# Row-max path of the attention scores: hi/lo split moved ahead of the transpose, one shared staging tile, row loads moved to the Activation queue, and the SP output/residual step moved by one group

A Trainium2 kernel in raw Bass, reviewed for correctness before it was run.

## The reference

~~~python
import numpy as np
import jax
import jax.numpy as jnp
def _softmax(x, axis=-1):
    return jax.nn.softmax(x, axis=axis)
def _gelu(x):
    return jax.nn.gelu(x, approximate=True)
def _silu(x):
    return jax.nn.silu(x)
def _sigmoid(x):
    return jax.nn.sigmoid(x)
def _layernorm(x, axis=-1, eps=1e-05):
    m = jnp.mean(x, axis=axis, keepdims=True)
    v = jnp.var(x, axis=axis, keepdims=True)
    return (x - m) / jnp.sqrt(v + eps)
def _scatter_add(tgt, idx, src, axis=0):
    return tgt.at[idx].add(src)
def _segment_sum(src, seg, n):
    return jax.ops.segment_sum(src, seg, n)
kernel_name = 'mk_prb_d1_jaxref_r8_948615'
def setup_inputs(seed: int=0):
    np.random.seed(seed)
    _w = jnp.asarray
    def _L0_attn_setup():
        import jax, jax.numpy as jnp
        import numpy as np
        D_MODEL = 128
        N_HEADS = 16
        HEAD_DIM = D_MODEL // N_HEADS
        def _rope(x):
            B = x.shape[0]
            half = HEAD_DIM // 2
            theta = 1.0 / 10000.0 ** (jnp.arange(0, HEAD_DIM, 2, dtype=jnp.float32) / HEAD_DIM)
            pos = jnp.arange(B, dtype=jnp.float32)
            ang = pos[:, None] * theta[None, :]
            ang2 = jnp.concatenate([ang, ang], axis=-1)
            cos = jnp.cos(ang2)[:, None, None, :]
            sin = jnp.sin(ang2)[:, None, None, :]
            neg_half = jnp.concatenate([x[..., :half], -x[..., half:]], axis=-1)
            return x * cos + neg_half * sin
        key = jax.random.key(seed)
        k_x, k_q, k_k, k_v = jax.random.split(key, 4)
        B, S = (4, 256)
        scale = 1.0 / np.sqrt(D_MODEL)
        x = jax.random.normal(k_x, (B, S, D_MODEL), dtype=jnp.float32)
        Wq = jax.random.normal(k_q, (D_MODEL, D_MODEL), dtype=jnp.float32) * scale
        Wk = jax.random.normal(k_k, (D_MODEL, D_MODEL), dtype=jnp.float32) * scale
        Wv = jax.random.normal(k_v, (D_MODEL, D_MODEL), dtype=jnp.float32) * scale
        return {'x': x, 'Wq': Wq, 'Wk': Wk, 'Wv': Wv}
    _L0_attn_in = _L0_attn_setup()
    def _L0_ffn_setup():
        import jax, jax.numpy as jnp
        import numpy as np
        HIDDEN = 128
        MOE_INTER = 64
        SHARED_INTER = 256
        N_EXPERTS = 32
        TOP_K = 6
        N_GROUP = 8
        TOPK_GROUP = 4
        ROUTED_SCALE = 2.5
        def _relu2(x):
            return jnp.square(jax.nn.relu(x))
        def _router(x, gate_w, e_bias):
            T = x.shape[0]
            logits = x.astype(jnp.float32) @ gate_w.astype(jnp.float32).T
            scores = jax.nn.sigmoid(logits)
            sc = scores + e_bias[None, :]
            g = sc.reshape(T, N_GROUP, N_EXPERTS // N_GROUP)
            group_scores = jax.lax.top_k(g, 2)[0].sum(-1)
            group_idx = jax.lax.top_k(group_scores, TOPK_GROUP)[1]
            group_mask = jnp.zeros_like(group_scores).at[jnp.arange(T)[:, None], group_idx].set(1.0)
            score_mask = jnp.repeat(group_mask, N_EXPERTS // N_GROUP, axis=1)
            masked = jnp.where(score_mask > 0, sc, 0.0)
            topk_idx = jax.lax.stop_gradient(jax.lax.top_k(masked, TOP_K)[1])
            topk_w = jnp.take_along_axis(scores, topk_idx, axis=1)
            topk_w = topk_w / (topk_w.sum(-1, keepdims=True) + 1e-20)
            topk_w = topk_w * ROUTED_SCALE
            return (topk_idx, topk_w)
        if __name__ == '__main__':
            out = reference(**setup_inputs())
            print(out.shape, out.dtype)
        key = jax.random.key(seed)
        ks = jax.random.split(key, 6)
        s = 0.02
        return {'hidden_states': jax.random.normal(ks[0], (2, 128, HIDDEN), jnp.float32), 'gate_w': jax.random.normal(ks[1], (N_EXPERTS, HIDDEN), jnp.float32) * s, 'e_bias': jnp.zeros((N_EXPERTS,), jnp.float32), 'up_w': jax.random.normal(ks[2], (N_EXPERTS, MOE_INTER, HIDDEN), jnp.float32) * s, 'down_w': jax.random.normal(ks[3], (N_EXPERTS, HIDDEN, MOE_INTER), jnp.float32) * s, 'shared_up_w': jax.random.normal(ks[4], (SHARED_INTER, HIDDEN), jnp.float32) * s, 'shared_down_w': jax.random.normal(ks[5], (HIDDEN, SHARED_INTER), jnp.float32) * s}
    _L0_ffn_in = _L0_ffn_setup()
    _d = {'L0_attn_x': _L0_attn_in['x'], 'L0_attn_Wq': _L0_attn_in['Wq'], 'L0_attn_Wk': _L0_attn_in['Wk'], 'L0_attn_Wv': _L0_attn_in['Wv'], 'L0_ffn_gate_w': _L0_ffn_in['gate_w'], 'L0_ffn_e_bias': _L0_ffn_in['e_bias'], 'L0_ffn_up_w': _L0_ffn_in['up_w'], 'L0_ffn_down_w': _L0_ffn_in['down_w'], 'L0_ffn_shared_up_w': _L0_ffn_in['shared_up_w'], 'L0_ffn_shared_down_w': _L0_ffn_in['shared_down_w']}
    _x0 = _d['L0_attn_x']
    _d['L0_attn_x'] = jax.random.normal(jax.random.fold_in(jax.random.key(seed), 1), (8, 512, 128), dtype=_x0.dtype)
    del _x0
    return _d
def reference(L0_attn_x, L0_attn_Wq, L0_attn_Wk, L0_attn_Wv, L0_ffn_gate_w, L0_ffn_e_bias, L0_ffn_up_w, L0_ffn_down_w, L0_ffn_shared_up_w, L0_ffn_shared_down_w):
    def _L0_attn_ref(x, Wq, Wk, Wv):
        import jax, jax.numpy as jnp
        import numpy as np
        D_MODEL = 128
        N_HEADS = 16
        HEAD_DIM = D_MODEL // N_HEADS
        def _rope(x):
            B = x.shape[0]
            half = HEAD_DIM // 2
            theta = 1.0 / 10000.0 ** (jnp.arange(0, HEAD_DIM, 2, dtype=jnp.float32) / HEAD_DIM)
            pos = jnp.arange(B, dtype=jnp.float32)
            ang = pos[:, None] * theta[None, :]
            ang2 = jnp.concatenate([ang, ang], axis=-1)
            cos = jnp.cos(ang2)[:, None, None, :]
            sin = jnp.sin(ang2)[:, None, None, :]
            neg_half = jnp.concatenate([x[..., :half], -x[..., half:]], axis=-1)
            return x * cos + neg_half * sin
        B, S, D = x.shape
        q = (x @ Wq.T).reshape(B, S, N_HEADS, HEAD_DIM)
        k = (x @ Wk.T).reshape(B, S, N_HEADS, HEAD_DIM)
        v = (x @ Wv.T).reshape(B, S, N_HEADS, HEAD_DIM)
        q = _rope(q)
        k = _rope(k)
        q = q.transpose(0, 2, 1, 3)
        k = k.transpose(0, 2, 1, 3)
        v = v.transpose(0, 2, 1, 3)
        scores = jnp.einsum('bhqd,bhkd->bhqk', q, k) / np.sqrt(HEAD_DIM)
        weights = jax.nn.softmax(scores, axis=-1)
        out = jnp.einsum('bhqk,bhkd->bhqd', weights, v)
        return out.transpose(0, 2, 1, 3).reshape(B, S, D)
    def _L0_ffn_ref(hidden_states, gate_w, e_bias, up_w, down_w, shared_up_w, shared_down_w):
        import jax, jax.numpy as jnp
        import numpy as np
        HIDDEN = 128
        MOE_INTER = 64
        SHARED_INTER = 256
        N_EXPERTS = 32
        TOP_K = 6
        N_GROUP = 8
        TOPK_GROUP = 4
        ROUTED_SCALE = 2.5
        def _relu2(x):
            return jnp.square(jax.nn.relu(x))
        def _router(x, gate_w, e_bias):
            T = x.shape[0]
            logits = x.astype(jnp.float32) @ gate_w.astype(jnp.float32).T
            scores = jax.nn.sigmoid(logits)
            sc = scores + e_bias[None, :]
            g = sc.reshape(T, N_GROUP, N_EXPERTS // N_GROUP)
            group_scores = jax.lax.top_k(g, 2)[0].sum(-1)
            group_idx = jax.lax.top_k(group_scores, TOPK_GROUP)[1]
            group_mask = jnp.zeros_like(group_scores).at[jnp.arange(T)[:, None], group_idx].set(1.0)
            score_mask = jnp.repeat(group_mask, N_EXPERTS // N_GROUP, axis=1)
            masked = jnp.where(score_mask > 0, sc, 0.0)
            topk_idx = jax.lax.stop_gradient(jax.lax.top_k(masked, TOP_K)[1])
            topk_w = jnp.take_along_axis(scores, topk_idx, axis=1)
            topk_w = topk_w / (topk_w.sum(-1, keepdims=True) + 1e-20)
            topk_w = topk_w * ROUTED_SCALE
            return (topk_idx, topk_w)
        if __name__ == '__main__':
            out = reference(**setup_inputs())
            print(out.shape, out.dtype)
        B, S, H = hidden_states.shape
        x = hidden_states.reshape(-1, H)
        T = x.shape[0]
        topk_idx, topk_w = _router(x, gate_w, e_bias)
        combine = jnp.zeros((T, N_EXPERTS), topk_w.dtype).at[jnp.arange(T)[:, None], topk_idx].add(topk_w)
        h = _relu2(jnp.einsum('th,eih->tei', x, up_w))
        h = h * combine[:, :, None]
        moe_out = jnp.einsum('tei,ehi->th', h, down_w)
        shared = _relu2(x @ shared_up_w.T) @ shared_down_w.T
        return (moe_out + shared).reshape(B, S, H)
    x = L0_attn_x
    xn = _layernorm(x, axis=-1)
    x = x + _L0_attn_ref(xn, L0_attn_Wq, L0_attn_Wk, L0_attn_Wv) + _L0_ffn_ref(xn, L0_ffn_gate_w, L0_ffn_e_bias, L0_ffn_up_w, L0_ffn_down_w, L0_ffn_shared_up_w, L0_ffn_shared_down_w)
    return x
_drawn_inputs = setup_inputs
def setup_inputs(seed=0):
    import zlib
    import numpy as np
    out = dict(_drawn_inputs(seed))
    spreads = {'L0_ffn_e_bias': (0.0, 0.766)}
    factors = {'L0_ffn_gate_w': 7.839,
     'L0_ffn_up_w': 6.144,
     'L0_ffn_down_w': 5.59,
     'L0_ffn_shared_up_w': 3.086,
     'L0_ffn_shared_down_w': 2.8}
    for name, (base, spread) in spreads.items():
        noise = np.random.default_rng([zlib.crc32(name.encode()), seed]).standard_normal(out[name].shape)
        drawn = base * np.exp(spread * noise) if base else spread * noise
        out[name] = jnp.asarray(drawn.astype(out[name].dtype))
    for name, factor in factors.items():
        out[name] = (out[name] * factor).astype(out[name].dtype)
    return out
~~~

## The kernel before

This version passed the check below.

Parts that the change does not touch are left out, as marked.

~~~python
from contextlib import ExitStack
import concourse.bass as bass
import numpy as np
from concourse import mybir
F32 = mybir.dt.float32
F32R = mybir.dt.float32r
ALU = mybir.AluOpType
ACT = mybir.ActivationFunctionType
AXX = mybir.AxisListType.X
P = 128
B, T, D = 8, 512, 128
TT = T // P
NT = B * TT
H, HD = 16, 8
QUAD = 4
NQ = H // QUAD
NE, EI = 32, 64
SI = 256
NG, GE = 8, 4
TOPG, TOPK = 4, 6
ROUTED_SCALE = 2.5
SLICES = NE * EI // P
EPS = P // EI
NSH = SI // P
PARTS = 3
VW = 32
LOW, MARK = -3.0e38, 3.0e38
EPS_LN = 1e-5
TWO_ONES = np.array([0x3F803F80], np.uint32).view(np.float32)[0]
UNITS = B * SLICES
STEPS = B * NQ
COPIES = 4
ROWS = COPIES * HD
SC_ROWS = ROWS + 1
ST_ROWS = ROWS + 3
SIDE = 64
TILES = TT * QUAD
GATES = 4
RING = 2
RELUS = 4
STORES = 8
LOADS = 4
MAXES = 4
LAG = 2
AHEAD = 12
FIRST_AHEAD = 8
SC_HEAD = (1, 0, 3, 2)
SC_AT = {}
def place_scores():
    at = TILES + FIRST_AHEAD
    for u in range(UNITS):
        due = min(TILES * (u // TT + 1) + AHEAD + (u % TT + 1) * QUAD, TILES * STEPS)
        left = max(0, due - at)
        if u < TT:
            left = min(left, QUAD + 1)
        for h in range(QUAD):
# ... lines 57 to 59 left out
            left -= n
    assert at == TILES * STEPS
place_scores()
def build(nc, x, wqT, wkT, wvT, gateT, e_bias, upT, down, shared_upT, shared_down, rope, ident_d,
          expert_rows, head_rows, out):
    ctx = ExitStack()
    with ctx:
        def sb(name, shape, dt=F32):
            return ctx.enter_context(nc.sbuf_tensor(name, shape, dt))
        def sem(name):
            return ctx.enter_context(nc.semaphore(name))
        q_dram = nc.dram_tensor("q_stack", (H, COPIES, HD, B * T), F32).ap()
        k_dram = nc.dram_tensor("k_stack", (H, COPIES, HD, B * T), F32).ap()
        gate_dram = nc.dram_tensor("gate_rows", (B * NE, T), F32).ap()
# ... lines 74 to 78 left out
        fac = sb("fac", [P, 2 * B])
        ident = sb("ident", [P, P])
        gate_at = sb("gate_at", [P, RING, GATES, T])
        x_in = gate_at[:].rearrange("p r g t -> p (r g t)").rearrange("p (n d) -> p n d", d=D)
        stats = sb("stats", [P, NT, 6]); mv = sb("mv", [P, NT, 2])
        ln = sb("ln", [P, 4, NT])
        qk32 = sb("qk32", [P, 2, B * T])
        stacks = sb("stacks", [P, NQ, 2, 2, T], F32R)
        qk_parts = sb("qk_parts", [P, 2, 2, T], F32R)
        x_res = sb("x_res", [P, TT, D])
# ... lines 89 to 93 left out
        g = sb("g", [P, 2, T])
        sh = sb("sh", [P, NSH, T])
        gates = sb("gates", [P, TT, NE])
        gT = sb("gT", [NE, T])
        att_sb = sb("att_sb", [P, T])
        rec = sb("rec", [P, TT * QUAD])
        att_y = sb("att_y", [P, TT, NQ, QUAD * HD])
        y = sb("y", [P, 2, T])
        nmax = sb("nmax", [P, 2, TILES])
        m_parts = sb("m_parts", [TILES, 2, 2, P], F32R)
        sig = sb("sig", [P, NT, NE])
        sc = sb("sc", [P, TT, NE]); tmp = sb("tmp", [P, TT, NE])
        pair = sb("pair", [P, 6, TT, NG])
        gsc = sb("gsc", [P, TT, NG + TOPG]); gtop = sb("gtop", [P, TT, 8])
        gmark = sb("gmark", [P, TT, NG + TOPG])
        msk = sb("msk", [P, TT, NE + 2]); etop = sb("etop", [P, TT, 8]); emark = sb("emark", [P, TT, NE + 2])
        wsum = sb("wsum", [P, 2, TT])
        bank = [ctx.enter_context(nc.psum_tensor(n, [P, 512], F32))
                for n in ("sc0", "sc1", "st0", "st1", "pv", "upb", "tr", "acc")]
        qk_b = (bank[4], bank[7])
        sc_b, st_b, pv_b, up_b, tr_b, acc_b = bank[0:2], bank[2:4], bank[4], bank[5], bank[6], bank[7]
        x_ld = [sem(f"x_ld{i}") for i in range(B)]
        w_ld = sem("w_ld"); w2_ld = sem("w2_ld"); x_res_ld = sem("x_res_ld")
        st_ld = [sem(f"st_ld{j}") for j in range(NQ)]
        m_ld = [sem(f"m_ld{j}") for j in range(NQ)]
        gate_ld = [sem(f"gate_ld{i}") for i in range(RING)]
        stored = sem("stored"); gate_stored = sem("gate_stored"); y_stored = sem("y_stored")
        set_ready = sem("set_ready")
        link = sem("link"); var_ready = sem("var_ready"); std_ready = sem("std_ready"); inv_ready = sem("inv_ready")
        xn_ready = sem("xn_ready"); xn_pool = sem("xn_pool"); xnT_psum = sem("xnT_psum"); xnT_ready = sem("xnT_ready")
        logit_ready = sem("logit_ready"); sig_ready = sem("sig_ready")
        route_step = sem("route_step"); gates_ready = sem("gates_ready"); gT_ready = sem("gT_ready")
        proj_ready = sem("proj_ready"); qk32_ready = sem("qk32_ready")
        hi_ready = sem("hi_ready"); lo_ready = sem("lo_ready")
        s_done = sem("s_done"); s_read = sem("s_read")
        m_turned = sem("m_turned"); m_hi = sem("m_hi"); m_lo = sem("m_lo")
        t_done = sem("t_done"); probs_ready = sem("probs_ready")
        pv_done = sem("pv_done"); att_ready = sem("att_ready"); att_turned = sem("att_turned")
        rec_ready = sem("rec_ready"); atty_ready = sem("atty_ready")
        v_done = sem("v_done"); v_ready = sem("v_ready")
        gate_turned = sem("gate_turned")
        up_done = sem("up_done"); relu_ready = sem("relu_ready")
        gated_ready = sem("gated_ready"); g_ready = sem("g_ready")
        sh_done = sem("sh_done"); sh_relu = sem("sh_relu"); sh_ready = sem("sh_ready")
        down_done = sem("down_done"); shdown_done = sem("shdown_done")
        sum_ready = sem("sum_ready"); y_ready = sem("y_ready")
        V_UNIT, SH_UNIT, GATE_UNIT = 3, (7, 11), 12
        MAX_KT, ATT_KT = 1, 2
        SHDOWN_UNIT = (4, 5)
        SQUARE_UNIT = (8, 13)
        SPLIT_UNIT = (5, 6, 7, 8)
        SUM_UNIT, Y_UNIT = 2, 4
        DVE_LN, POOL_LN = (0, 1, 4, 5), (2, 3, 6, 7)
        LN_GROUPS = (slice(0, TT), slice(TT, NT // 2), slice(NT // 2, NT))
        LOGITS = {0: 0, 1: 1, 2: 1, 3: 1, 4: 2, 5: 2, 6: 2, 7: 2}
        SIG_TILES = LN_GROUPS
        NW1 = 6
        ROUTE_AT = (0, 2, 5, 7, 9, 11, 13, 15, 18, 20)
        ROUTE_PIECES, ROUTE_STEPS = len(ROUTE_AT) - 1, ROUTE_AT[-1]
        PRELUDE = [("x", 0), ("q", 0), ("k", 0), ("logits", 0), ("x", 1), ("q", 1), ("k", 1), ("std", 2), ("sig", 0),
# ... lines 154 to 158 left out
        FIRST_SCORE = 12
        ROUTE_FROM = 2
# ... lines 161 to 163 left out
        def max_column(i):
            side, pr, qt = head_at(i)
            return side * (2 * TT) + pr * TT + qt
        def wait(eng, semaphore, count):
            if count > 0:
                eng.wait_ge(semaphore, count)
        block = ctx.enter_context(nc.Block())
        @block.sync
        def _(sp):
            def load_x(i):
                sp.dma_start(x_in[:, i * TT:(i + 1) * TT, :],
                             x[i * T:(i + 1) * T, :].rearrange("(t p) d -> p t d", p=P)).then_inc(x_ld[i], 16)
            def store_parts(b):
                t_at = slice(b * T, (b + 1) * T)
                for w, dram, copies in ((0, q_dram, ((0, 1), (2, 3))), (1, k_dram, ((0, 2), (1, 3)))):
                    for part, ready in ((0, hi_ready), (1, lo_ready)):
                        sp.wait_ge(ready, b * 2 + w + 1)
                        for c in copies[part]:
                            sp.dma_start(dram[:, c, :, t_at], qk_parts[:, w, part, :].bitcast(F32)
                                         ).then_inc(stored, 16)
            def load_stack(b, j):
                t_at = slice(b * T, (b + 1) * T)
                sp.wait_ge(stored, (b + 1) * (STORES * 16))
                for w, dram in ((0, q_dram), (1, k_dram)):
                    rows = dram[j * QUAD:(j + 1) * QUAD, :, :, t_at].rearrange("(r e) c d t -> e (c d) r t", e=2)
                    for e in range(2):
                        sp.dma_start(stacks[e * SIDE:e * SIDE + ROWS, j, w, :, :].bitcast(F32), rows[e]
                                     ).then_inc(st_ld[j], 16)
            def load_max(s):
                sp.wait_ge(m_lo, s + 1)
                wait(sp, t_done, (s - NQ + 1) * TILES)
                for e in range(2):
                    for part in range(2):
                        row = e * SIDE + SC_ROWS + part
                        sp.dma_start(stacks[row:row + 1, s % NQ, 0, :, :].rearrange("o r (q t) -> o (r q) t", t=P)
                                     .bitcast(F32),
                                     m_parts[e * 2 * TT:(e + 1) * 2 * TT, s % 2, part, :].bitcast(F32)
                                     ).then_inc(m_ld[s % NQ], 16)
            def store_gates(b):
                sp.wait_ge(gT_ready, b + 1)
                sp.dma_start(gate_dram[b * NE:(b + 1) * NE, :], gT[:]).then_inc(gate_stored, 16)
            def load_gates(group):
                b, j = group // NQ, group % NQ
                if j == 0:
                    sp.wait_ge(gate_stored, (b + 1) * 16)
                wait(sp, g_ready, (group - RING + 1) * GATES)
                for e in range(EPS):
                    sp.dma_start(gate_at[e * EI:(e + 1) * EI, group % RING, :, :],
                                 gate_dram[b * NE:(b + 1) * NE, :].rearrange("(j n e) t -> j e n t", n=GATES, e=EPS)[j, e]
                                 .partition_broadcast(EI)).then_inc(gate_ld[group % RING], 16)
            def load_residual(b):
                wait(sp, sum_ready, b)
                sp.dma_start(x_res[:], x[b * T:(b + 1) * T, :].rearrange("(t p) d -> p t d", p=P)
                             ).then_inc(x_res_ld, 16)
            def store_y(b):
                sp.wait_ge(y_ready, b + 1)
                sp.dma_start(out[b * T:(b + 1) * T, :].rearrange("(t p) d -> p t d", p=P),
                             y[:, 1, :].rearrange("p (t d) -> p t d", d=D)).then_inc(y_stored, 16)
            load_x(0)
            for dst, src in ((ident, ident_d), (wq, wqT), (wk, wkT), (fac, rope), (gate, gateT)):
                sp.dma_start(dst[:], src).then_inc(w_ld, 16)
            sp.dma_start(ebias[:], e_bias.partition_broadcast(P)).then_inc(w_ld, 16)
            for i in range(1, B):
                load_x(i)
            sp.dma_start(wv[:], wvT).then_inc(w2_ld, 16)
            sp.dma_start(sup[:], shared_upT).then_inc(w2_ld, 16)
            store_parts(0)
            load_stack(0, 0)
            load_stack(0, 1)
            sp.dma_start(up[:], upT).then_inc(w2_ld, 16)
            sp.dma_start(sdn[:], shared_down.rearrange("(n p) d -> p n d", p=P)).then_inc(w2_ld, 16)
            sp.dma_start(dn[:], down.rearrange("(n p) d -> p n d", p=P)).then_inc(w2_ld, 16)
            load_stack(0, 2)
            load_stack(0, 3)
            load_residual(0)
            store_gates(0)
            sp.wait_ge(xn_ready, len(DVE_LN))
            sp.wait_ge(xn_pool, len(POOL_LN))
            load_gates(0)
            load_max(0)
            store_parts(1)
            for s in range(STEPS):
                b, j = s // NQ, s % NQ
                if s + 1 < STEPS:
                    if j == NQ - 1:
                        store_gates(b + 1)
                    load_gates(s + 1)
                    load_max(s + 1)
                if j == 0 and b:
                    store_y(b - 1)
                    load_residual(b)
                if j == 2 and b + 2 < B:
                    store_parts(b + 2)
                if b + 1 < B:
                    sp.wait_ge(t_done, (s + 1) * TILES)
                    load_stack(b + 1, j)
            store_y(B - 1)
            sp.wait_ge(y_stored, B * 16)
        @block.gpsimd
        def _(pool):
            def set_rows(quads):
                for e in range(2):
                    at = slice(e * SIDE + ROWS, (e + 1) * SIDE)
                    for w in range(2):
                        last = nc.gpsimd.memset(stacks[at, quads, w].bitcast(F32), float(w))
                last.then_inc(set_ready, 1)
            def set_v(i, count):
# ... lines 271 to 273 left out
            def split(b, k):
                w, part = k // 2, k % 2
                src = qk32[:, w, b * T:(b + 1) * T]
                if part == 0:
                    pool.wait_ge(qk32_ready, (b - 1) * 2 + w + 1)
                    pool.wait_ge(stored, b * (STORES * 16))
                    nc.gpsimd.tensor_copy(qk_parts[:, w, 0, :], src).then_inc(hi_ready, 1)
                else:
                    pool.wait_ge(hi_ready, b * 2 + w + 1)
                    nc.gpsimd.tensor_tensor(qk_parts[:, w, 1, :], src, qk_parts[:, w, 0, :].bitcast(F32),
                                            ALU.subtract).then_inc(lo_ready, 1)
            def square(b, i):
                pool.wait_ge(sh_relu, b * NSH + i + 1)
                nc.gpsimd.tensor_tensor(sh[:, i, :], sh[:, i, :], sh[:, i, :], ALU.mult).then_inc(sh_ready, 1)
            def gating(u):
# ... lines 289 to 292 left out
                nc.gpsimd.tensor_tensor(gated[:, u % 2, :], gate_at[:, group % RING, u % GATES, :],
                                        relu[:, u % RELUS, :], ALU.mult).then_inc(gated_ready, 1)
                wait(pool, down_done, u - 1)
                pool.wait_ge(gated_ready, u + 1)
                nc.gpsimd.tensor_tensor(g[:, u % 2, :], gated[:, u % 2, :], relu[:, u % RELUS, :],
                                        ALU.mult).then_inc(g_ready, 1)
            def finish(b):
                pool.wait_ge(sum_ready, b + 1)
                pool.wait_ge(atty_ready, (b + 1) * NQ)
                wait(pool, y_stored, b * 16)
                nc.gpsimd.tensor_tensor(y[:, 1, :], y[:, 0, :], att_y[:].rearrange("p t j c -> p (t j c)"),
                                        ALU.add).then_inc(y_ready, 1)
# ... lines 305 to 308 left out
            for i in POOL_LN:
                pool.wait_ge(inv_ready, 1 if i < B // 2 else 2)
                for t in range(i * TT, (i + 1) * TT):
                    last = nc.gpsimd.tensor_scalar(xn[:, t, :], x_in[:, t, :], mv[:, t, 0:1], ln[:, 1, t:t + 1],
# ... lines 313 to 333 left out
        def _(act):
            def std(i):
                act.wait_ge(var_ready, i + 1)
                nc.scalar.activation(ln[:, 1, LN_GROUPS[i]], ln[:, 0, LN_GROUPS[i]], ACT.Sqrt).then_inc(std_ready, 1)
            def rotate(i, w):
                act.wait_ge(proj_ready, i * 2 + w + 1)
                scale = fac[:, i * 2 + w:i * 2 + w + 1]
                if i == 0:
                    nc.scalar.activation(qk_parts[:, w, 0, :], qk_b[w][:], ACT.Copy, scale=scale
                                         ).then_inc(hi_ready, 1)
                else:
                    nc.scalar.activation(qk32[:, w, i * T:(i + 1) * T], qk_b[w][:], ACT.Copy, scale=scale
                                         ).then_inc(qk32_ready, 1)
            def router_scores(i):
                act.wait_ge(logit_ready, (1, B // 2, B)[i])
                tiles = SIG_TILES[i]
                n = tiles.stop - tiles.start
# ... lines 351 to 354 left out
            def v_out(b):
                act.wait_ge(v_done, b + 1)
                if b < 2:
                    act.wait_ge(set_ready, (3, 6)[b])
                wait(act, pv_done, (b - 1) * SLICES)
                src = (tr_b if b else up_b)[:]
                nc.scalar.activation(v_aug[:, b % 2, :, :, 0:HD],
                                     src.rearrange("p (t h d) -> p t h d", t=TT, h=H),
                                     ACT.Copy).then_inc(v_ready, 1)
            def shared_relu(b, i):
                act.wait_ge(sh_done, b * NSH + i + 1)
                wait(act, shdown_done, (b - 1) * NSH + i + 1)
                nc.scalar.activation(sh[:, i, :], (tr_b if b else up_b)[:], ACT.Relu).then_inc(sh_relu, 1)
            def max_high(s):
                act.wait_ge(m_turned, s + 1)
                if s >= 2:
                    act.wait_ge(m_ld[(s - 2) % NQ], ((s - 2) // NQ + 1) * (MAXES * 16))
                nc.scalar.activation(m_parts[:, s % 2, 0, :], tr_b[0:TILES, 0:P], ACT.Copy).then_inc(m_hi, 1)
            def gate_out(b):
                act.wait_ge(gate_turned, b + 1)
                wait(act, gate_stored, b * 16)
                nc.scalar.activation(gT[:, :], tr_b[0:NE, :], ACT.Copy).then_inc(gT_ready, 1)
            def exponent(u, h):
                act.wait_ge(t_done, u * QUAD + h + 1)
                if h == 0:
                    wait(act, pv_done, u - 1)
                nc.scalar.activation(probs[:, u % 2, h, :], st_b[h % 2][:], ACT.Exp).then_inc(probs_ready, 1)
            def relu_out(u):
                act.wait_ge(up_done, u + 1)
                wait(act, g_ready, u - RELUS + 1)
                nc.scalar.activation(relu[:, u % RELUS, :], up_b[:], ACT.Relu).then_inc(relu_ready, 1)
            def att_evac(q):
                act.wait_ge(pv_done, (q + 1) * TT)
                wait(act, att_turned, q)
                nc.scalar.activation(att_sb[:], pv_b[:], ACT.Copy).then_inc(att_ready, 1)
            std(0)
            act.wait_ge(w_ld, NW1 * 16)
            for kind, i in PRELUDE:
                if kind == "x":
                    act.wait_ge(xnT_psum, i + 1)
                    nc.scalar.activation(xnT[:, i * T:(i + 1) * T], bank[5 + i % 2][:], ACT.Copy
                                         ).then_inc(xnT_ready, 1)
                elif kind in ("q", "k"):
                    rotate(i, "qk".index(kind))
                    if kind == "k" and i == 0:
                        std(1)
                elif kind == "std":
                    std(i)
                elif kind == "sig":
                    router_scores(i)
                elif kind == "gate":
                    gate_out(0)
                elif kind == "v":
                    v_out(0)
                elif kind == "shared":
                    shared_relu(0, i)
            max_high(0)
            for u in range(UNITS):
                b, n, kt, q = u // SLICES, u % SLICES, u % TT, u // TT
                exponent(u, 0)
                exponent(u, 1)
                if u:
                    relu_out(u - 1)
                exponent(u, 2)
                exponent(u, 3)
                if kt == 0 and q:
                    att_evac(q - 1)
                if kt == MAX_KT and q + 1 < STEPS:
                    max_high(q + 1)
                if b + 1 < B:
                    if n == V_UNIT:
                        v_out(b + 1)
                    if n in SH_UNIT:
                        shared_relu(b + 1, SH_UNIT.index(n))
                    if n == GATE_UNIT:
                        gate_out(b + 1)
            relu_out(UNITS - 1)
            att_evac(STEPS - 1)
        @block.vector
        def _(dve):
            done = [0]
            def then(ins):
                done[0] += 1
                ins.then_inc(link, 1)
                dve.wait_ge(link, done[0])
            def stats_of(tiles):
                for t in range(tiles.start, tiles.stop):
                    if t % TT == 0:
                        dve.wait_ge(x_ld[t // TT], 16)
                    last = nc.vector.bn_stats(stats[:, t, :], x_in[:, t, :])
                then(last)
# ... lines 446 to 449 left out
            def invert(i):
                tiles = LN_GROUPS[i]
                dve.wait_ge(std_ready, i + 1)
                l4 = [ln[:, k, tiles] for k in range(4)]
                then(nc.vector.reciprocal(l4[2], l4[1]))
# ... lines 455 to 463 left out
            def first_low(w):
                dve.wait_ge(hi_ready, w + 1)
                nc.vector.scalar_tensor_tensor(qk_parts[:, w, 1, :], qk_b[w][:], fac[:, w:w + 1],
                                               qk_parts[:, w, 0, :].bitcast(F32), ALU.mult, ALU.subtract
                                               ).then_inc(lo_ready, 1)
            def route(b, piece):
                count = [ROUTE_AT[piece]]
                def then(ins):
                    count[0] += 1
                    ins.then_inc(route_step, 1)
                    dve.wait_ge(route_step, b * ROUTE_STEPS + count[0])
                tiles = slice(b * TT, (b + 1) * TT)
                e4 = sc[:].rearrange("p t (g e) -> p t g e", e=GE)
                pr = lambda n: pair[:, n, :, :]
                if piece == 0:
                    dve.wait_ge(sig_ready, LOGITS[b] + 1)
                    then(nc.vector.tensor_tensor(sc[:], sig[:, tiles, :],
                                                 ebias[:, :].unsqueeze(1).to_broadcast([P, TT, NE]), ALU.add))
# ... lines 482 to 521 left out
                elif piece == 8:
                    then(nc.vector.reciprocal(wsum[:, 0, :], wsum[:, 1, :]))
                    then(nc.vector.tensor_scalar(wsum[:, 1, :], wsum[:, 0, :], ROUTED_SCALE, None, ALU.mult))
                    wait(dve, gate_turned, b)
                    nc.vector.tensor_tensor(gates[:], tmp[:],
                                            wsum[:, 1, :].unsqueeze(2).to_broadcast([P, TT, NE]), ALU.mult
                                            ).then_inc(gates_ready, 1)
                assert count[0] == ROUTE_AT[piece + 1]
            def row_max(tile):
                s, i = tile // TILES, tile % TILES
                dve.wait_ge(s_done, tile + 1)
                if i == 0:
                    wait(dve, m_turned, s - 1)
                at = max_column(i)
                nc.vector.tensor_reduce(out=nmax[:, s % 2, at:at + 1], in_=sc_b[i % 2][:],
                                        op=ALU.max, axis=AXX, negate=True).then_inc(s_read, 1)
            def max_low(s):
                dve.wait_ge(m_hi, s + 1)
                nc.vector.tensor_tensor(m_parts[:, s % 2, 1, :], tr_b[0:TILES, 0:P],
                                        m_parts[:, s % 2, 0, :].bitcast(F32), ALU.subtract).then_inc(m_lo, 1)
            def att_out(q):
                j = q % NQ
                dve.wait_ge(att_turned, q + 1)
                if j == 0:
                    wait(dve, y_ready, q // NQ)
                a4 = tr_b[:].rearrange("p (n c) -> p n c", c=VW)
                nc.vector.reciprocal(rec[:].unsqueeze(2), a4[:, :, HD:HD + 1]).then_inc(rec_ready, 1)
                dve.wait_ge(rec_ready, q + 1)
                nc.vector.tensor_tensor(att_y[:, :, j, :].rearrange("p t (h d) -> p t h d", d=HD),
                                        a4[:, :, 0:HD].rearrange("p (t h) d -> p t h d", h=QUAD),
                                        rec[:].rearrange("p (t h) -> p t h", h=QUAD).unsqueeze(3)
                                        .to_broadcast([P, TT, QUAD, HD]), ALU.mult).then_inc(atty_ready, 1)
            def add_residual(b):
                dve.wait_ge(x_res_ld, (b + 1) * 16)
                dve.wait_ge(down_done, (b + 1) * SLICES)
                wait(dve, y_ready, b)
                nc.vector.tensor_tensor(y[:, 0, :], acc_b[:], x_res[:].rearrange("p t d -> p (t d)"),
                                        ALU.add).then_inc(sum_ready, 1)
# ... lines 560 to 572 left out
            then(invert(2))
            nc.vector.sem_inc(inv_ready, 1)
            for i in DVE_LN[2:]:
                normalise(i)
            for i in range(TILES):
                row_max(i)
                if ROUTE_FROM <= i < ROUTE_FROM + ROUTE_PIECES:
                    route(0, i - ROUTE_FROM)
            for i in range(FIRST_AHEAD):
                row_max(TILES + i)
                if i == 2:
                    max_low(0)
            for u in range(UNITS):
                b, n, kt, q = u // SLICES, u % SLICES, u % TT, u // TT
                for h in range(QUAD):
                    if kt == (MAX_KT + 1) % TT and h == 0 and q + 1 < STEPS:
                        max_low(q + 1)
                    if n == SUM_UNIT and h == 0 and b:
                        add_residual(b - 1)
                    if kt == ATT_KT + 1 and h == 0 and q:
                        att_out(q - 1)
                    for tile in SC_AT[u, h]:
                        row_max(tile)
                    if h == 1 and 1 <= n <= ROUTE_PIECES and b + 1 < B:
                        route(b + 1, n - 1)
            att_out(STEPS - 1)
            add_residual(B - 1)
        @block.tensor
        def _(pe):
            def transpose_x(i):
                if i in DVE_LN:
                    pe.wait_ge(xn_ready, DVE_LN.index(i) + 1)
                else:
                    pe.wait_ge(xn_pool, POOL_LN.index(i) + 1)
                if i >= 2:
                    pe.wait_ge(xnT_ready, i - 1)
                for t in range(TT):
                    last = nc.tensor.transpose(bank[5 + i % 2][:, t * P:(t + 1) * P], xn[:, i * TT + t, :], ident[:])
                last.then_inc(xnT_psum, 1)
            def project(i, w):
# ... lines 613 to 619 left out
            def logits(b):
                pe.wait_ge(xnT_ready, b + 1)
                for t in range(b * TT, (b + 1) * TT):
                    at = t % (NT // 2) * NE
                    m = nc.tensor.matmul(st_b[t // (NT // 2)][:, at:at + NE], xnT[:, t * P:(t + 1) * P], gate[:],
                                         start=True, stop=True)
                m.then_inc(logit_ready, 1)
            def make_v(b):
                for t in range(TT):
                    m = nc.tensor.matmul((tr_b if b else up_b)[:, t * P:(t + 1) * P],
                                         xnT[:, b * T + t * P:b * T + (t + 1) * P], wv[:], start=True, stop=True)
                m.then_inc(v_done, 1)
            def shared_up(b, i):
                nc.tensor.matmul((tr_b if b else up_b)[:], sup[:, i * P:(i + 1) * P], xnT[:, b * T:(b + 1) * T],
                                 start=True, stop=True).then_inc(sh_done, 1)
            def gate_transpose(b):
                pe.wait_ge(gates_ready, b + 1)
                for t in range(TT):
                    m = nc.tensor.transpose(tr_b[0:NE, t * P:(t + 1) * P], gates[:, t, :], ident[:])
                m.then_inc(gate_turned, 1)
            def max_transpose(s):
                pe.wait_ge(s_read, (s + 1) * TILES)
                nc.tensor.transpose(tr_b[0:TILES, 0:P], nmax[:, s % 2, :], ident[:]).then_inc(m_turned, 1)
            def att_transpose(q):
                pe.wait_ge(att_ready, q + 1)
                for t in range(TT):
                    m = nc.tensor.transpose(tr_b[:, t * P:(t + 1) * P], att_sb[:, t * P:(t + 1) * P], ident[:])
                m.then_inc(att_turned, 1)
            def score(tile):
                s, i = tile // TILES, tile % TILES
                side, pr, qt = head_at(i)
                rows = slice(side * SIDE, side * SIDE + SC_ROWS)
                if i == 0:
                    pe.wait_ge(st_ld[s % NQ], (s // NQ + 1) * (LOADS * 16))
                    if s in (0, 2):
                        pe.wait_ge(set_ready, (1, 4)[s // 2])
                wait(pe, s_read, tile - 1)
                nc.tensor.matmul(sc_b[i % 2][:], stacks[rows, s % NQ, 0, pr, qt * P:(qt + 1) * P],
                                 stacks[rows, s % NQ, 1, pr, :], start=True, stop=True).then_inc(s_done, 1)
            def weights_product(u, h):
                j, kt = u // TT % NQ, u % TT
                side, pr = h % 2, h // 2
                rows = slice(side * SIDE, side * SIDE + ST_ROWS)
                if kt == 0 and h == 0:
                    pe.wait_ge(m_ld[j], (u // SLICES + 1) * (MAXES * 16))
                wait(pe, probs_ready, u * QUAD + h - 1)
                nc.tensor.matmul(st_b[h % 2][:], stacks[rows, j, 1, pr, kt * P:(kt + 1) * P],
                                 stacks[rows, j, 0, pr, :], start=True, stop=True).then_inc(t_done, 1)
            def pv(u):
                b, j, kt = u // SLICES, u // TT % NQ, u % TT
# ... lines 670 to 672 left out
                if kt == 0:
                    wait(pe, att_ready, u // TT)
                for h in range(QUAD):
                    m = nc.tensor.matmul(pv_b[h * VW:(h + 1) * VW, :], v_aug[:, b % 2, kt, j * QUAD + h, :],
                                         probs[:, u % 2, h, :], start=kt == 0, stop=kt == TT - 1)
                m.then_inc(pv_done, 1)
            def down_slice(src, weights, first, end):
                for t in range(TT):
                    m = nc.tensor.matmul(acc_b[:, t * P:(t + 1) * P], src[:, t * P:(t + 1) * P], weights,
                                         start=first and t == 0, stop=end, skip_group_check=True)
                return m
            def expert_down(u):
                b, n = u // SLICES, u % SLICES
                pe.wait_ge(g_ready, u + 1)
                if n == 0:
                    wait(pe, sum_ready, b)
                down_slice(g[:, u % 2, :], dn[:, n, :], n == 0, n == SLICES - 1).then_inc(down_done, 1)
            def shared_down(b, i):
                pe.wait_ge(sh_ready, b * NSH + i + 1)
                down_slice(sh[:, i, :], sdn[:, i, :], False, False).then_inc(shdown_done, 1)
            def expert_up(u):
                b, n = u // SLICES, u % SLICES
                wait(pe, relu_ready, u)
                nc.tensor.matmul(up_b[:], up[:, n * P:(n + 1) * P], xnT[:, b * T:(b + 1) * T],
                                 start=True, stop=True).then_inc(up_done, 1)
# ... lines 698 to 721 left out
            rest = work[FIRST_SCORE:]
            for i in range(TILES):
                score(i)
                for kind, n in rest[i * len(rest) // TILES:(i + 1) * len(rest) // TILES]:
                    prelude(kind, n)
            pe.wait_ge(gT_ready, 1)
            max_transpose(0)
            for i in range(FIRST_AHEAD):
                score(TILES + i)
            pe.wait_ge(qk32_ready, 2 * (B - 1))
            pe.wait_ge(sig_ready, len(SIG_TILES))
            pe.wait_ge(w2_ld, 5 * 16)
            pe.wait_ge(sh_relu, NSH)
            for u in range(UNITS):
                b, n, kt, q = u // SLICES, u % SLICES, u % TT, u // TT
                for h in range(QUAD):
                    weights_product(u, h)
                    for tile in SC_AT[u, h]:
                        score(tile)
                    if h == 1 and u:
                        pv(u - 1)
                if kt == MAX_KT and q + 1 < STEPS:
                    if q == 0:
                        pe.wait_ge(m_lo, 1)
                    elif n == 1 or b + 1 == B:
                        wait(pe, atty_ready, q - 1)
                    elif n == 5:
                        pe.wait_ge(v_ready, b + 2)
                    elif n == 9:
                        pe.wait_ge(sh_relu, (b + 1) * NSH + 1)
                    else:
                        pe.wait_ge(gT_ready, b + 2)
                    max_transpose(q + 1)
                if kt == ATT_KT and q:
                    if q < STEPS - 1:
                        pe.wait_ge(m_lo, q + 2)
                    else:
                        pe.wait_ge(atty_ready, q - 1)
                    att_transpose(q - 1)
                if b + 1 < B:
                    if n == V_UNIT:
                        wait(pe, atty_ready, q)
                        if b == 0:
                            pe.wait_ge(m_lo, 2)
                        make_v(b + 1)
                    if n in SH_UNIT:
                        pe.wait_ge(atty_ready, q)
                        shared_up(b + 1, SH_UNIT.index(n))
                    if n == GATE_UNIT:
                        pe.wait_ge(sh_relu, (b + 2) * NSH)
                        gate_transpose(b + 1)
                if n in SHDOWN_UNIT:
                    shared_down(b, SHDOWN_UNIT.index(n))
# ... lines 775 to 778 left out
            for u in range(UNITS - LAG, UNITS):
                expert_down(u)
            pe.wait_ge(atty_ready, STEPS - 1)
            att_transpose(STEPS - 1)
def kernel(L0_attn_x, L0_attn_Wq, L0_attn_Wk, L0_attn_Wv, L0_ffn_gate_w, L0_ffn_e_bias, L0_ffn_up_w,
           L0_ffn_down_w, L0_ffn_shared_up_w, L0_ffn_shared_down_w):
# ... lines 785 to 791 left out
    rope = np.tile(np.stack([turn / np.sqrt(HD), turn], axis=1).reshape(2 * B, HD).T, (H, 1)).astype(np.float32)
# ... lines 793 to 795 left out
    arrays = {
# ... lines 797 to 808 left out
        "expert_rows": np.tile(np.eye(NE, dtype=np.float32), (PARTS, 1)),
        "head_rows": np.repeat(np.tile(np.eye(QUAD, dtype=np.float32), (PARTS, 1)), T // 2, axis=1) * TWO_ONES,
    }
    nc = bacc.Bacc("TRN2", target_bir_lowering=False, num_devices=1)
    args = [nc.dram_tensor(f"in_{n}", a.shape, mybir.dt.from_np(a.dtype), kind="ExternalInput").ap()
            for n, a in arrays.items()]
    out = nc.dram_tensor("out", (B * T, D), F32, kind="ExternalOutput").ap()
# ... lines 816 to 819 left out
~~~

## The change

The negated row maxima are split into a float32r high part and a low remainder on VectorE while still in column form. One 32-column transpose then carries both parts, ScalarE copies the result out of PSUM once, and ScalarE itself starts two DMAs of two rows each, in place of four single-row DMAs queued on SP. This removes the ACT-to-DVE round trip through `tr_b`, shortens the path from the last row maximum to the weights product, and takes the max loads off the busy SP queue. `CUT_SLOT` sets where in the VectorE stream the split is issued.

~~~diff
--- before.py
+++ after.py
@@ -39,9 +39,9 @@
 RING = 2
 RELUS = 4
 STORES = 8
 LOADS = 4
-MAXES = 4
+MAXES = 2
 LAG = 2
 AHEAD = 12
 FIRST_AHEAD = 8
 SC_HEAD = (1, 0, 3, 2)
@@ -99,9 +99,10 @@
         rec = sb("rec", [P, TT * QUAD])
         att_y = sb("att_y", [P, TT, NQ, QUAD * HD])
         y = sb("y", [P, 2, T])
         nmax = sb("nmax", [P, 2, TILES])
-        m_parts = sb("m_parts", [TILES, 2, 2, P], F32R)
+        n_parts = sb("n_parts", [P, 2, 2, 2 * TT], F32R)
+        m_parts = sb("m_parts", [2 * TILES, P], F32R)
         sig = sb("sig", [P, NT, NE])
         sc = sb("sc", [P, TT, NE]); tmp = sb("tmp", [P, TT, NE])
         pair = sb("pair", [P, 6, TT, NG])
         gsc = sb("gsc", [P, TT, NG + TOPG]); gtop = sb("gtop", [P, TT, 8])
@@ -125,9 +126,9 @@
         route_step = sem("route_step"); gates_ready = sem("gates_ready"); gT_ready = sem("gT_ready")
         proj_ready = sem("proj_ready"); qk32_ready = sem("qk32_ready")
         hi_ready = sem("hi_ready"); lo_ready = sem("lo_ready")
         s_done = sem("s_done"); s_read = sem("s_read")
-        m_turned = sem("m_turned"); m_hi = sem("m_hi"); m_lo = sem("m_lo")
+        n_hi = sem("n_hi"); n_lo = sem("n_lo"); m_turned = sem("m_turned"); m_ready = sem("m_ready")
         t_done = sem("t_done"); probs_ready = sem("probs_ready")
         pv_done = sem("pv_done"); att_ready = sem("att_ready"); att_turned = sem("att_turned")
         rec_ready = sem("rec_ready"); atty_ready = sem("atty_ready")
         v_done = sem("v_done"); v_ready = sem("v_ready")
@@ -138,8 +139,9 @@
         down_done = sem("down_done"); shdown_done = sem("shdown_done")
         sum_ready = sem("sum_ready"); y_ready = sem("y_ready")
         V_UNIT, SH_UNIT, GATE_UNIT = 3, (7, 11), 12
         MAX_KT, ATT_KT = 1, 2
+        CUT_SLOT = 0
         SHDOWN_UNIT = (4, 5)
         SQUARE_UNIT = (8, 13)
         SPLIT_UNIT = (5, 6, 7, 8)
         SUM_UNIT, Y_UNIT = 2, 4
@@ -188,18 +190,8 @@
                     rows = dram[j * QUAD:(j + 1) * QUAD, :, :, t_at].rearrange("(r e) c d t -> e (c d) r t", e=2)
                     for e in range(2):
                         sp.dma_start(stacks[e * SIDE:e * SIDE + ROWS, j, w, :, :].bitcast(F32), rows[e]
                                      ).then_inc(st_ld[j], 16)
-            def load_max(s):
-                sp.wait_ge(m_lo, s + 1)
-                wait(sp, t_done, (s - NQ + 1) * TILES)
-                for e in range(2):
-                    for part in range(2):
-                        row = e * SIDE + SC_ROWS + part
-                        sp.dma_start(stacks[row:row + 1, s % NQ, 0, :, :].rearrange("o r (q t) -> o (r q) t", t=P)
-                                     .bitcast(F32),
-                                     m_parts[e * 2 * TT:(e + 1) * 2 * TT, s % 2, part, :].bitcast(F32)
-                                     ).then_inc(m_ld[s % NQ], 16)
             def store_gates(b):
                 sp.wait_ge(gT_ready, b + 1)
                 sp.dma_start(gate_dram[b * NE:(b + 1) * NE, :], gT[:]).then_inc(gate_stored, 16)
             def load_gates(group):
@@ -239,18 +231,16 @@
             store_gates(0)
             sp.wait_ge(xn_ready, len(DVE_LN))
             sp.wait_ge(xn_pool, len(POOL_LN))
             load_gates(0)
-            load_max(0)
             store_parts(1)
             for s in range(STEPS):
                 b, j = s // NQ, s % NQ
                 if s + 1 < STEPS:
                     if j == NQ - 1:
                         store_gates(b + 1)
                     load_gates(s + 1)
-                    load_max(s + 1)
-                if j == 0 and b:
+                if j == 1 and b:
                     store_y(b - 1)
                     load_residual(b)
                 if j == 2 and b + 2 < B:
                     store_parts(b + 2)
@@ -364,13 +354,19 @@
             def shared_relu(b, i):
                 act.wait_ge(sh_done, b * NSH + i + 1)
                 wait(act, shdown_done, (b - 1) * NSH + i + 1)
                 nc.scalar.activation(sh[:, i, :], (tr_b if b else up_b)[:], ACT.Relu).then_inc(sh_relu, 1)
-            def max_high(s):
+            def load_max(s):
                 act.wait_ge(m_turned, s + 1)
-                if s >= 2:
-                    act.wait_ge(m_ld[(s - 2) % NQ], ((s - 2) // NQ + 1) * (MAXES * 16))
-                nc.scalar.activation(m_parts[:, s % 2, 0, :], tr_b[0:TILES, 0:P], ACT.Copy).then_inc(m_hi, 1)
+                if s:
+                    act.wait_ge(m_ld[(s - 1) % NQ], ((s - 1) // NQ + 1) * (MAXES * 16))
+                nc.scalar.activation(m_parts[:], tr_b[0:2 * TILES, 0:P], ACT.Copy).then_inc(m_ready, 1)
+                act.wait_ge(m_ready, s + 1)
+                for e in range(2):
+                    row = e * SIDE + SC_ROWS
+                    act.dma_start(stacks[row:row + 2, s % NQ, 0, :, :].rearrange("o r (q t) -> o (r q) t", t=P)
+                                  .bitcast(F32), m_parts[e * TILES:(e + 1) * TILES, :].bitcast(F32)
+                                  ).then_inc(m_ld[s % NQ], 16)
             def gate_out(b):
                 act.wait_ge(gate_turned, b + 1)
                 wait(act, gate_stored, b * 16)
                 nc.scalar.activation(gT[:, :], tr_b[0:NE, :], ACT.Copy).then_inc(gT_ready, 1)
@@ -407,9 +403,9 @@
                 elif kind == "v":
                     v_out(0)
                 elif kind == "shared":
                     shared_relu(0, i)
-            max_high(0)
+            load_max(0)
             for u in range(UNITS):
                 b, n, kt, q = u // SLICES, u % SLICES, u % TT, u // TT
                 exponent(u, 0)
                 exponent(u, 1)
@@ -419,9 +415,9 @@
                 exponent(u, 3)
                 if kt == 0 and q:
                     att_evac(q - 1)
                 if kt == MAX_KT and q + 1 < STEPS:
-                    max_high(q + 1)
+                    load_max(q + 1)
                 if b + 1 < B:
                     if n == V_UNIT:
                         v_out(b + 1)
                     if n in SH_UNIT:
@@ -530,16 +526,20 @@
             def row_max(tile):
                 s, i = tile // TILES, tile % TILES
                 dve.wait_ge(s_done, tile + 1)
                 if i == 0:
-                    wait(dve, m_turned, s - 1)
+                    wait(dve, n_lo, s - 1)
                 at = max_column(i)
                 nc.vector.tensor_reduce(out=nmax[:, s % 2, at:at + 1], in_=sc_b[i % 2][:],
                                         op=ALU.max, axis=AXX, negate=True).then_inc(s_read, 1)
-            def max_low(s):
-                dve.wait_ge(m_hi, s + 1)
-                nc.vector.tensor_tensor(m_parts[:, s % 2, 1, :], tr_b[0:TILES, 0:P],
-                                        m_parts[:, s % 2, 0, :].bitcast(F32), ALU.subtract).then_inc(m_lo, 1)
+            def cut_max(s):
+                dve.wait_ge(s_read, (s + 1) * TILES)
+                wait(dve, m_turned, s)
+                src = nmax[:, s % 2, :].rearrange("p (e c) -> p e c", e=2)
+                nc.vector.tensor_copy(n_parts[:, :, 0, :], src).then_inc(n_hi, 1)
+                dve.wait_ge(n_hi, s + 1)
+                nc.vector.tensor_tensor(n_parts[:, :, 1, :], src, n_parts[:, :, 0, :].bitcast(F32), ALU.subtract
+                                        ).then_inc(n_lo, 1)
             def att_out(q):
                 j = q % NQ
                 dve.wait_ge(att_turned, q + 1)
                 if j == 0:
@@ -578,16 +578,16 @@
                 row_max(i)
                 if ROUTE_FROM <= i < ROUTE_FROM + ROUTE_PIECES:
                     route(0, i - ROUTE_FROM)
             for i in range(FIRST_AHEAD):
+                if i == 0:
+                    cut_max(0)
                 row_max(TILES + i)
-                if i == 2:
-                    max_low(0)
             for u in range(UNITS):
                 b, n, kt, q = u // SLICES, u % SLICES, u % TT, u // TT
                 for h in range(QUAD):
-                    if kt == (MAX_KT + 1) % TT and h == 0 and q + 1 < STEPS:
-                        max_low(q + 1)
+                    if kt == MAX_KT and h == (CUT_SLOT if q else 1) and q + 1 < STEPS:
+                        cut_max(q + 1)
                     if n == SUM_UNIT and h == 0 and b:
                         add_residual(b - 1)
                     if kt == ATT_KT + 1 and h == 0 and q:
                         att_out(q - 1)
@@ -637,10 +637,12 @@
                 for t in range(TT):
                     m = nc.tensor.transpose(tr_b[0:NE, t * P:(t + 1) * P], gates[:, t, :], ident[:])
                 m.then_inc(gate_turned, 1)
             def max_transpose(s):
-                pe.wait_ge(s_read, (s + 1) * TILES)
-                nc.tensor.transpose(tr_b[0:TILES, 0:P], nmax[:, s % 2, :], ident[:]).then_inc(m_turned, 1)
+                pe.wait_ge(n_lo, s + 1)
+                nc.tensor.transpose(tr_b[0:2 * TILES, 0:P],
+                                    n_parts[:].rearrange("p e k c -> p (e k c)").bitcast(F32), ident[:]
+                                    ).then_inc(m_turned, 1)
             def att_transpose(q):
                 pe.wait_ge(att_ready, q + 1)
                 for t in range(TT):
                     m = nc.tensor.transpose(tr_b[:, t * P:(t + 1) * P], att_sb[:, t * P:(t + 1) * P], ident[:])
@@ -741,9 +743,9 @@
                     if h == 1 and u:
                         pv(u - 1)
                 if kt == MAX_KT and q + 1 < STEPS:
                     if q == 0:
-                        pe.wait_ge(m_lo, 1)
+                        pe.wait_ge(m_ready, 1)
                     elif n == 1 or b + 1 == B:
                         wait(pe, atty_ready, q - 1)
                     elif n == 5:
                         pe.wait_ge(v_ready, b + 2)
@@ -753,17 +755,17 @@
                         pe.wait_ge(gT_ready, b + 2)
                     max_transpose(q + 1)
                 if kt == ATT_KT and q:
                     if q < STEPS - 1:
-                        pe.wait_ge(m_lo, q + 2)
+                        pe.wait_ge(m_ready, q + 2)
                     else:
                         pe.wait_ge(atty_ready, q - 1)
                     att_transpose(q - 1)
                 if b + 1 < B:
                     if n == V_UNIT:
                         wait(pe, atty_ready, q)
                         if b == 0:
-                            pe.wait_ge(m_lo, 2)
+                            pe.wait_ge(m_ready, 2)
                         make_v(b + 1)
                     if n in SH_UNIT:
                         pe.wait_ge(atty_ready, q)
                         shared_up(b + 1, SH_UNIT.index(n))
~~~

## The check

The check is the build for the chip, then a run in the instruction-level simulator with its race detector on. The run must end, and the outputs must be finite and agree with the reference within bounds. The ways it can end:

A. it passes
B. a data race: two accesses to the same memory (SBUF, PSUM or DRAM) that nothing orders, a PSUM bank conflict among them
C. a semaphore race: a wait that different increments can meet, or an increment or clear that is not ordered with a wait and can change what the wait sees
D. deadlock or hang: instructions wait on each other for ever, whether the build finds the cycle, the simulator stops, or the run times out
E. NaN or inf turns up in an output or on the way
F. wrong values: finite, but they differ from the reference by more than the check allows
G. a read of memory that was never written or still holds another tile's data, or an access out of bounds
H. the build refuses the kernel: no space, an operand or instruction that the hardware rules do not allow, or a check of the builder such as low-precision accumulation
I. the chip stops the program with an error

## The review, before the run

**Slot of the split on VectorE (least trust).** `cut_max(s)` begins with `dve.wait_ge(s_read, (s + 1) * TILES)`. Only `row_max` increments `s_read`, and it runs on this same engine. Every tile of step s must therefore be issued earlier in the VectorE stream, or the engine waits on itself.

In the unit loop the call stands before `for tile in SC_AT[u, h]: row_max(tile)`. The counts from `place_scores` are:
- `at` starts at 16 + 8 = 24.
- u=0: due 32, left 8, capped by `min(left, QUAD + 1)` to 5. Tiles 24..28 are placed and `at` is 29.
- u=1: due 36, left 7, capped to 5. Tiles 29..33 are placed.
- u=2 and u=3 also take 5 each, so `at` is 44. u=4 takes 4, so `at` is 48. From then on each unit takes 4.

For q >= 1, `at` is exactly 16(q+2) after the kt=0 unit. `cut_max(q+1)` at kt=1, h=0 then finds its tiles issued (48 for q=1, 512 for q=30).

For q=0 the condition `h == (CUT_SLOT if q else 1)` puts `cut_max(1)` at u=1, h=1, before `SC_AT[1, 1]`. It waits for `s_read >= 32`. At that point tiles 0..28 plus `SC_AT[1, 0]` are issued, so slot 0 would have to hold three tiles: 29, 30 and 31.

The lines that compute `n` are hidden. An even spread of 5 over 4 slots gives 2,1,1,1 (or 1,1,1,2). The steady one tile per slot fits the pairing in `SC_HEAD`. With 2,1,1,1 the count stands at 31, and tile 31 lies in the very slot behind the wait. The other spread leaves 30. Either way VectorE stops for good. PE then waits on `n_lo` or `s_read`, and ScalarE on `m_turned`. The old code had slack: PE waited for these maxima only at the end of u=1, and `max_low(1)` came at u=2.

**`cut_max(0)`.** It comes after all 16 first `row_max` calls. Safe.

**`n_parts`, single buffer.** `wait(dve, m_turned, s)` orders the rewrite after the previous transpose. PE waits `n_lo >= s+1`, and `n_hi` orders the two VectorE writes. Safe.

**`nmax`, two buffers.** `wait(dve, n_lo, s - 1)` means the cut of s-2 has finished. Safe.

**`m_parts`, single buffer.** ScalarE waits for the full `m_ld[(s - 1) % NQ]` count before it rewrites, and for `m_ready` before it starts the DMAs. Safe.

**Stack rows 33 and 34.** The explicit `t_done` wait is gone. ScalarE has already passed `t_done >= 16q+8` through its exponents, against the 16(q-2) needed for step q-3 in the same slot. Scores read only rows 0..32 of each side. The memset is ordered through `set_ready`, the scores, `s_read`, `n_lo` and `m_turned`. Safe.

**`m_ld` counts.** Two DMAs of 16 make 32 per step, matching `MAXES = 2` on both waiters. Neither wait can be met by a partial or later increment. Safe.

**`tr_b`.** VectorE no longer reads the max transpose, so `m_ready` replaces `m_lo` with the same indices (1, 2, q+2). The waits for v, shared, gate and attention users are unchanged. No bank conflict found.

**Layout.** Transposed row = e*16 + k*8 + (pr*4+qt). Sixteen source rows flatten into two destination rows of 8x128, high then low. Unequal shapes of equal size already occur in `store_parts`. Partition starts for the compute engines are 0.

**Numerics.** The same shift reaches every key of a query and cancels in the softmax.

**SP.** At j=1, `load_gates(s+1)` still precedes `store_y(b-1)`. `y_ready` needs unit 16b+4, whose gates are already loaded. `x_res` is still guarded by `sum_ready`. No cycle found.

**Space.** SBUF use shrinks, and one semaphore is added.

Chances: A 0.15, B 0.04, C 0.02, D 0.72, E 0.01, F 0.02, G 0.01, H 0.03, I 0.00.

Forecast: D

## The result

The version deadlocked.

~~~text
DeadlockException: Deadlock detected!
simulate(): machine quiescent with 10 timeline(s) still parked — deadlock:
  core 0 I-126: parked on SemWait { wait: SyncWait { sync_type: semaphore, id: 148, ant_name: Some("t_done"), wait_mode: sem_ge_imm, wait_value: Some(16), wait_reg: None }, receive_overhead_ns: 0 }
  core 0 I-1446: parked on SemWait { wait: SyncWait { sync_type: semaphore, id: 146, ant_name: Some("m_turned"), wait_mode: sem_ge_imm, wait_value: Some(2), wait_reg: None }, receive_overhead_ns: 4 }
  core 0 I-3588: parked on SemWait { wait: SyncWait { sync_type: semaphore, id: 143, ant_name: Some("s_read"), wait_mode: sem_ge_imm, wait_value: Some(32), wait_reg: None }, receive_overhead_ns: 11 }
  core 0 I-5570: parked on DeviceAcquire { device: Engine { engine: PE, component: WAIT_STAGE }, role: OTHER, parts: DeviceParts { mask: 65535, mode: 0 } }
  core 0 I-5570: parked on SemWait { wait: SyncWait { sync_type: semaphore, id: 143, ant_name: Some("s_read"), wait_mode: sem_ge_imm, wait_value: Some(32), wait_reg: None }, receive_overhead_ns: 29 }
  core 0 I-5572: parked on DeviceAcquire { device: Engine { engine: PE, component: WAIT_STAGE }, role: OTHER, parts: DeviceParts { mask: 65535, mode: 0 } }
  core 0 I-567: parked on SemWait { wait: SyncWait { sync_type: semaphore, id: 159, ant_name: Some("relu_ready"), wait_mode: sem_ge_imm, wait_value: Some(2), wait_reg: None }, receive_overhead_ns: 35 }
  core 0 I-569: parked on DeviceAcquire { device: Engine { engine: Pool, component: WAIT_STAGE }, role: OTHER, parts: DeviceParts { mask: 65535, mode: 0 } }
  core 0 I-571: parked on DeviceAcquire { device: Engine { engine: Pool, component: WAIT_STAGE }, role: OTHER, parts: DeviceParts { mask: 65535, mode: 0 } }
  core 0 I-573: parked on DeviceAcquire { device: Engine { engine: Pool, component: WAIT_STAGE }, role: OTHER, parts: DeviceParts { mask: 65535, mode: 0 } }
  Core 0: DVE waits for an instruction of its own.
  Core 0: DVE is stuck at I-3588 (EventSemaphore, just before kernel.py:538): s_read (Sem143) is 31 and must be >= 32. DVE I-3593 (TensorReduce, kernel.py:532) would add 1, but comes 3 instructions after this wait, on the same engine; 480 more instructions would add to it.
  Core 0: PL is stuck at I-567 (TensorTensor, kernel.py:283): relu_ready (Sem159) is 1 and must be >= 2. ACT I-1457 (Activation, kernel.py:381) would add 1, but comes 7 instructions after I-1446, where ACT is stuck; 126 more instructions would add to it.
[cut]
~~~

## The repair

A later version passed the same check. Against the failing version:

~~~diff
--- before.py
+++ after.py
@@ -579,19 +579,19 @@
                 if ROUTE_FROM <= i < ROUTE_FROM + ROUTE_PIECES:
                     route(0, i - ROUTE_FROM)
             for i in range(FIRST_AHEAD):
                 if i == 0:
                     cut_max(0)
                 row_max(TILES + i)
             for u in range(UNITS):
                 b, n, kt, q = u // SLICES, u % SLICES, u % TT, u // TT
                 for h in range(QUAD):
-                    if kt == MAX_KT and h == (CUT_SLOT if q else 1) and q + 1 < STEPS:
+                    if kt == MAX_KT and h == (CUT_SLOT if q else 2) and q + 1 < STEPS:
                         cut_max(q + 1)
                     if n == SUM_UNIT and h == 0 and b:
                         add_residual(b - 1)
                     if kt == ATT_KT + 1 and h == 0 and q:
                         att_out(q - 1)
                     for tile in SC_AT[u, h]:
                         row_max(tile)
                     if h == 1 and 1 <= n <= ROUTE_PIECES and b + 1 < B:
                         route(b + 1, n - 1)
~~~

## Why

**The fault.** `cut_max(s)` opens with `dve.wait_ge(s_read, (s + 1) * TILES)`. Only `row_max` increments `s_read`, and `row_max` runs on the same engine. In the failing version the calls in the unit loop are placed by `if kt == MAX_KT and h == (CUT_SLOT if q else 1) and q + 1 < STEPS:`. For q = 0 that is u = 1, h = 1, ahead of that slot's `for tile in SC_AT[u, h]: row_max(tile)`. `cut_max(1)` needs 2 * 16 = 32 reductions.

**The count.**
- The schedule starts at 16 + 8 = 24 tiles.
- For u = 0, due is 16 + 12 + 4 = 32, so 8 are left, and `left = min(left, QUAD + 1)` cuts that to 5. Tiles 24 to 28 belong to u = 0.
- u = 1 also takes 5, tiles 29 to 33. Tile 31, the last of step 1, therefore falls somewhere inside u = 1.
- The tool prints "s_read (Sem143) is 31 and must be >= 32". Tiles 0 to 30 had been read, so `SC_AT[1, 0]` held tiles 29 and 30.
- The tool also says the missing TensorReduce "comes 3 instructions after this wait, on the same engine". That next reduction is tile 31.
- 31 + 1 + the "480 more" add up to 512, which is 16 * 32 tiles.

**Code order and the chain.** On VectorE the waiter, `cut_max(1)`, stands before the holder, `row_max(31)`, so VectorE waits for itself.

On PE, score(33) belongs to u = 1 and precedes `max_transpose(1)`, which follows the h loop. On PE only `wait(pe, s_read, tile - 1)` with tile = 33 asks for `s_read` 32, so I-5570 is score(33), waiting on VectorE.

ScalarE is parked on `m_turned` >= 2, the opening wait of `load_max(1)` at the end of its u = 1. It waits for the transpose that PE has not reached. `relu_out(1)` comes later in ScalarE's u = 2, so Pool's wait on `relu_ready` >= 2 is never met. SP's wait on `t_done` >= 16 is a further consequence.

**Why only the first step.** Up to u = 3 the cap makes the schedule advance by five. After u = 4 it stands at 48, and each later unit takes 4 until all 512 tiles are placed at u = 120. For q from 1 to 30 the kt = 0 unit ends at exactly 16(q + 2), so `CUT_SLOT = 0` at kt = 1 finds all its tiles issued. The version before had slack: its wait for these maxima was on PE, after the h loop of u = 1.

**The repair.** One number changes: `(CUT_SLOT if q else 1)` becomes `(CUT_SLOT if q else 2)`. `cut_max(1)` now follows the loop over `SC_AT[1, 1]`, whose first tile is 31, so the wait for 32 can be met. The next wait in `cut_max(1)` asks for `m_turned` >= 1, which `max_transpose(0)` supplies before the unit loop, and its wait on `n_hi` is met by the copy just before it. PE's score(33) needs only `s_read` 32, so no new cycle forms. The wait itself is kept and only the program order changes, so this is a cure and does not silence the check. The repaired version passed.

**Not involved.** `CUT_SLOT` for q >= 1, `MAXES = 2`, the DMAs moved to ScalarE's queue, the single `m_parts` tile, the m_lo to m_ready replacements and the move to `j == 1` all remain in the passing version.

**Not settled.** The lines that divide a unit's tiles over its slots are left out. The messages fix slot 0 of u = 1 at two tiles and tile 31 as the first of slot 1. ScalarE had passed its exponents of u = 1, so weights_product(1, 3) had run and score(33) lies in slot 3; the slot of tile 32 is not shown. Issuing the slot's reductions before the cut, with h = 1 kept, would satisfy the same count; not run.

## On a chip

Yes, the same program would hang on a chip: VectorE would stop at a semaphore wait whose missing increment comes from an instruction later in its own stream. This rests on the code, on the Trainium skill's PSUM page, which calls the VectorE queue strict FIFO, and on its page on debugging hangs, which lists unsatisfiable semaphore waits as a cause. No chip run is shown.

## The review in hindsight

The forecast was right. The deciding step was to notice that `cut_max` waits on a semaphore that only its own engine raises, and then to count issued reductions at the exact slot. The review ran the totals from `place_scores` (24, 29, 44, 48) instead of accepting the special case for q = 0 as deliberate.

With the division of tiles left out, it worked both likely spreads: 31 reductions for 2,1,1,1 and 30 for the other. It concluded that either leaves VectorE short of 32. The tool's 31 matches the first spread. The predicted chain also held: PE on `s_read`, ScalarE on `m_turned`.

The contrast with the version before was correct as well. There the transpose's wait for the maxima stood on PE after the h loop of u = 1, so moving the wait onto VectorE ahead of tile 31 removed the slack.

The passing repair keeps every other part that the review marked safe. No flaw that bears on the forecast shows in the reasoning; its "From then on each unit takes 4" holds up to u = 120, where the tiles run out.

## What to carry to other kernels

When a wait moves from a consumer engine to the engine that produces the counted increments, it becomes a constraint on program order: every increment it needs must stand earlier in that engine's own stream. Count the increments issued up to that exact slot, not up to the end of the trip. Where a generated schedule advances at a different rate in its first trips, count those trips separately; here the steady-state slot was right and only the first trip's special case was one slot early.
